# A change to a kernel

A Trainium2 kernel in raw Bass. Each change is traced through the code before it is run; then its result is given, and at the end why.

## The inputs

From the reference program:

~~~python
kernel_name = 'mk_adaln_d1_jaxref_r4_e992a8'
~~~

The reference program's inputs, by name, type and shape:

~~~text
L0_attn_x: float32 [2, 2048, 256]
L0_attn_Wq: float32 [256, 256]
L0_attn_bq: float32 [256]
L0_attn_Wk: float32 [256, 256]
L0_attn_bk: float32 [256]
L0_attn_Wv: float32 [256, 256]
L0_attn_bv: float32 [256]
L0_attn_Wo: float32 [256, 256]
L0_attn_bo: float32 [256]
L0_ffn_norm_gamma: float32 [256]
L0_ffn_slot_norm_gamma: float32 [256]
L0_ffn_slot_embeds: float32 [8, 128, 256]
L0_ffn_w1: float32 [8, 256, 1024]
L0_ffn_b1: float32 [8, 1024]
L0_ffn_w2: float32 [8, 1024, 256]
L0_ffn_b2: float32 [8, 256]
L0_c: float32 [2, 256]
L0_wmod: float32 [256, 1536]
~~~

## The kernel

This version passes the check below. Parts that the changes do not touch are left out, as marked.

~~~python
from contextlib import ExitStack
import concourse.bass as bass
from concourse import mybir
F32 = mybir.dt.float32
BF16 = mybir.dt.bfloat16
FP16 = mybir.dt.float16
I32 = mybir.dt.int32
U32 = mybir.dt.uint32
ALU = mybir.AluOpType
ACT = mybir.ActivationFunctionType
AX = mybir.AxisListType
P = 128
LN_EPS = 1e-5
GATE_MIN = 0.25
NORM_MIN = 1e-12
# ... lines 16 to 18 left out
    def next(self):
        self.n += 1
        return self.base + self.n
class Area:
    def __init__(self, whole, start=0):
        self.whole, self.at = whole, start
    def take(self, shape, dtype=F32):
        size = 1
        for s in shape:
            size *= s
        words = size if dtype in (F32, I32, U32) else (size + 1) // 2
        ap = self.whole[:, self.at:self.at + words]
        self.at += words
        assert self.at <= self.whole.shape[1], "area is full"
        if dtype != F32:
            ap = ap.bitcast(dtype)
        names = "abcd"[:len(shape)]
        sizes = dict(zip(names[1:], shape[1:]))
        return ap.rearrange(f"p ({' '.join(names)}) -> p {' '.join(names)}", **sizes) if len(shape) > 1 else ap
# ... lines 38 to 45 left out
def adaln_block(nc, x, Wq, bq, Wk, bk, Wv, bv, Wo, bo, gamma, slot_gamma, slot_embeds,
                w1, b1, w2, b2, c, wmod, out):
    B, L, D = x.shape
    E, S, _ = slot_embeds.shape
    HID = w1.shape[2]
    H = 16
    DH = D // H
    U = int(0.6 * 512)
    M = E * S
    NT = L // P
    DC = D // P
    HC = HID // P
    SCALE = 1.0 / DH ** 0.5
    RMS = D ** 0.5
    HALF = L // 2
    G = 4
    GW = G * P
    NG = NT // G
    TERMS = 6 * DH
    UP = U + 1
    CH = (U + P - 1) // P
    PAIRS = H // 2
    ROUNDS = 16
    LARGEST, FINITE = 3, 3.4028234663852886e38
    KBAR = HALF
    K1 = KBAR + 8
    SLOTS = 5
    UNITS = [(g, kind, cc) for g in range(NG) for kind, cc in
             ((("q", 0), ("q", 1), ("k", 0), ("k", 1)),
              (("k", 0), ("d", 0), ("q", 0), ("k", 1), ("d", 1), ("q", 1)))[g % 2]]
    NU = len(UNITS)
    MEAN_AT = 13
    opens = lambda u: u == 0 or UNITS[u - 1][0] < UNITS[u][0]
    LAST_FIRST_HALF = max(u for u in range(NU) if UNITS[u][2] == 0)
    K2 = K1 + HALF
# ... lines 81 to 92 stand in the diff
        def sem(name):
            return ctx.enter_context(nc.semaphore(name))
        PS = ctx.enter_context(nc.psum_tensor("psum", [P, 8, 512], F32))
        X = sb("x_res", [P, B, NT, D])
        Wqs, Wks, Wvs, Wos = (sb(n, [P, DC, D]) for n in ("Wq_sb", "Wk_sb", "Wv_sb", "Wo_sb"))
# ... lines 98 to 104 stand in the diff
        SNT = sb("slots_T", [P, DC, M])
        b1s = sb("b1_cols", [P, E, HC])
        identF = sb("identF", [P, P])
        identB = sb("identB", [P, P], BF16)
        onesB = sb("onesB", [P, P], BF16)
        below = sb("below", [P, P], BF16)
        same_head = sb("same_head", [P, P], BF16)
        iota = sb("iota", [P, UP], FP16)
        qidx = sb("qidx", [P, NT, 2], BF16)
        hcol = sb("hcol", [P, H])
        idx_rows = sb("idx_rows", [P, 2], BF16)
        stat6 = sb("stat6", [P, NT, 6])
        mv = sb("mean_var", [P, NT, 2])
        rs_v, rs_y, rs_a = sb("rs_v", [P, NT]), sb("rs_y", [P, NT]), sb("rs_a", [P, NT])
        rstd = sb("rstd", [P, NT])
        rms = sb("rms", [P, NT])
        ss = sb("sumsq", [P, NT])
# ... lines 122 to 131 left out
            return XN1[:, (g * DC + cc) * 2 + j // 2, (j % 2) * P:(j % 2 + 1) * P]
        onesF = sb("onesF", [P, P])
# ... lines 134 to 139 stand in the diff
        SMX = a.take([H, NT])
# ... lines 141 to 158 stand in the diff
        OS = a.take([CH * P])
        QS = a.take([2, UP], BF16)
        SK = a.take([2, NT, TERMS + 6], BF16)
        PX = a.take([4, 2, UP])
        OR = a.take([CH, DH + 1])
# ... lines 164 to 193 left out
        KS = [a.take([2056], BF16) for _ in range(2)]
# ... lines 195 to 213 left out
        a = Area(work)
# ... lines 215 to 217 left out
        EO = sb("expert_out", [P, E, D])
        zeros = EO[:].rearrange("p e d -> p (e d)")
# ... lines 220 to 232 stand in the diff
        xhat_ready, xT_ready, hT_ready = sem("xhat_ready"), sem("xT_ready"), sem("hT_ready")
        qk_ready, part1_ready, resid_ready = sem("qk_ready"), sem("part1_ready"), sem("resid_ready")
        part2_ready, parts_ready, hd_ready = sem("part2_ready"), sem("parts_ready"), sem("hdiff_ready")
        parts_out = [sem(f"parts_out{i}") for i in range(SLOTS)]
# ... lines 237 to 240 left out
        hbar_ready, kbar_ready, kbarp_ready, kbar_out = sem("hbar_ready"), sem("kbar_ready"), sem("kbarp_ready"), sem("kbar_out")
        kq_in = [sem(f"kq_in{i}") for i in range(2)]
# ... lines 243 to 258 left out
        xh2_ready, h2_ready, ss_ready = sem("xh2_ready"), sem("h2_ready"), sem("ss_ready")
# ... lines 260 to 270 left out
        x_v = x.rearrange("b (t p) d -> b p t d", p=P)
        out_v = out.rearrange("b (t p) d -> b t p d", p=P)
        rowv = lambda v: v.rearrange("(a d) -> a d", a=1).to_broadcast([P, D])
# ... lines 274 to 308 stand in the diff
                dram = q_parts[b] if kind == "q" else k_parts[b]
                sp.wait_ge(parts_ready, b * NU + u + 1)
                sp.dma_start(dram[:, cc * P:(cc + 1) * P, col:col + GW].rearrange("r p n -> p r n"),
                             SPL[:, u % SLOTS]).then_inc(parts_out[u % SLOTS], 16)
                if u == MEAN_AT + 2:
                    sp.wait_ge(kbarp_ready, b + 1)
                    for cc in range(DC):
                        sp.dma_start(k_parts[b][:, :, KBAR:K1].rearrange("r (c p) n -> p c r n", p=P)[:, cc], kbp[:, cc],
                                     allow_slow_non_contiguous=True).then_inc(kbar_out, 16)
            def head_to_sbuf(b, i, par):
                h0 = i * (2 * DH) + par * DH
                sp.wait_ge(base_ready, b * (H * NT) + i * 32 + (par + 1) * NT)
                at = 0
                for n in (3, 2, 1):
                    sp.dma_start(KS[par][at:at + n * DH, 0:K1 + HALF], k_parts[b][0:n, bass.ds(h0, DH), 0:K1 + HALF]).then_inc(kq_in[par], 16)
                    at += n * DH
                at = 0
                for r, n in ((0, 3), (1, 2), (2, 1)):
                    for k in range(n):
                        sp.dma_start(QS1[par][at:at + DH, :], q_parts[b][r, bass.ds(h0, DH), :]).then_inc(kq_in[par], 16)
                        at += DH
            def first_heads(b):
                for k in range(SLOTS):
                    sp.wait_ge(parts_out[k], 16 * (NU // SLOTS) * (b + 1))
                sp.wait_ge(kbar_out, 32 * (b + 1))
                for par in range(2):
                    head_to_sbuf(b, 0, par)
# ... lines 336 to 339 left out
            def queries_to_sbuf(b, g):
                col = (g // 2) * GW + (g % 2) * HALF
                if g == 3:
                    sp.wait_ge(qnT_ready, b * NT + G)
                for cc in range(DC):
                    sp.dma_start(QG[:, g % 3, cc], q_parts[b][:, cc * P:(cc + 1) * P, col:col + GW].rearrange("r p n -> p r n")).then_inc(qg_in[g % 3], 16)
            def attention_keys(b):
                sp.wait_ge(pads_ready, 3 * (b + 1))
                with sp.Fori(0, PAIRS) as i:
                    for par in range(2):
                        h0 = i * (2 * DH) + par * DH
                        sp.wait_ge(k2_used, b * H + i * 2 + (par + 1))
                        at = 0
                        for n in (3, 2, 1):
                            sp.dma_start(K2S[par][at:at + n * DH, :], k_parts[b][0:n, bass.ds(h0, DH), K1:KW]).then_inc(k2_in[par], 16)
# ... lines 355 to 359 left out
            def first_rows(b):
                for k in range(2):
                    sp.wait_ge(scattered[k], (b + 1) * PAIRS * CH * 16)
                for t in range((4, 2)[b]):
                    head_rows(b, t)
            def weights(b):
                sp.wait_ge(oT_used, B * H)
                for k in range(2):
                    sp.wait_ge(scattered[k], B * PAIRS * CH * 16)
# ... lines 369 to 371 left out
                for e in range(E):
# ... lines 373 to 380 left out
                    sp.dma_start(B2, b2[e:e + 1, :].to_broadcast([P, D])).then_inc(w2_in, 16)
            def results(b):
                with sp.Fori(0, NT // 2) as i:
                    for par in range(2):
                        sp.wait_ge(y_done, b * NT + i * 2 + (par + 3))
# ... lines 386 to 392 stand in the diff
            for u in range(NU):
                parts_to_dram(1, u)
                if u == share(G + 1)[-1]:
                    queries_to_sbuf(0, 3)
            attention_keys(0)
            first_heads(1)
# ... lines 399 to 401 left out
            sp.wait_ge(base_ready, 2 * NT + B * H * NT)
# ... lines 403 to 412 left out
            for par in range(2):
                sp.wait_ge(y_out[par], B * (NT // 2) * 16)
            sp.wait_ge(zero_out, 64)
        @block.gpsimd
# ... lines 417 to 423 stand in the diff
            g.memset(identF[:], 0.0)
            g.memset(identB[:], 0.0)
            g.memset(selh, 0.0)
# ... lines 427 to 433 left out
            sv = selh[0:H].rearrange("p (a c) -> p a c", c=H)
            g.affine_select(out=sv, in_=sv, compare_op=ALU.not_equal, fill=1.0, base=0, pattern=[[0, P // H], [-1, H]], channel_multiplier=1)
            g.iota(tmpI[:, 0:UP], pattern=[[1, UP]], base=0, channel_multiplier=0)
# ... lines 437 to 442 stand in the diff
                for k in range(3):
                    last = g.memset(steps[:, q, k:k + 1], (k + 1) << (29 - 2 * q) if q < 15 else (0, 1, 1)[k])
            last.then_inc(steps_ready, 1)
            def hdiff(b, i):
                pool.wait_ge(hT_ready, b * 8 + (2 * i + 2) * DC)
                if i:
                    pool.wait_ge(qk_ready, b * NU + NU // 2)
                for cc in range(DC):
                    g.tensor_tensor(HD[:, cc].rearrange("p (a n) -> p a n", a=2), hT(2 * i + 1, cc), hT(2 * i, cc), ALU.subtract).then_inc(hd_ready, 1)
            def third_part(b, u):
                pool.wait_ge(part2_ready, b * NU + u + 1)
                g.tensor_tensor(SPL[:, u % SLOTS, 2], R1[:, u % 3], SPL[:, u % SLOTS, 1], ALU.subtract).then_inc(parts_ready, 1)
                if u % 10 == 0:
                    hdiff(b, u // 10)
            def normalised(b, k):
                pool.wait_ge(xT_ready, b * 8 + (k - 1) * 2)
                for j in range(G):
                    t = (k // 2) * G + (k % 2) * (NT // 2) + j
                    last = g.tensor_scalar(XH[:, k % 2, j], X[:, b, t], mv[:, t, 0:1], rstd[:, t:t + 1], ALU.subtract, ALU.mult)
                last.then_inc(xhat_ready, 1)
            def value_bias(b, t):
                tt = token_tile(t)
# ... lines 465 to 470 stand in the diff
                g.tensor_tensor(X[:, b], X[:, b], gated[:].rearrange("p (o d) -> p o d", o=1).to_broadcast([P, NT, D]), ALU.add).then_inc(x_biased, 1)
            def shifts(b):
# ... lines 473 to 491 left out
            def attend(b):
                pool.wait_ge(v_done, NT * (b + 1))
                pool.wait_ge(v_ones, 1)
                def build(i, par, n):
# ... lines 496 to 499 left out
                    g.tensor_copy(Vh[:, par, :, 0:DH + 1], V[:, :, bass.ds(h, 1)].rearrange("p t o r -> p t (o r)")).then_inc(vh_ready, 1)
# ... lines 501 to 508 left out
                pool.wait_ge(zero_out, 64)
# ... lines 510 to 517 left out
            def experts(b):
# ... lines 519 to 525 left out
                def shift1(e, n):
                    g.tensor_tensor(E1[:, NT // 2:NT], LS[:, NT // 2:NT, bass.ds((e + n) * S, S)],
                                    MXR[:, bass.ds((e + n) * S, S)].rearrange("p (o s) -> p o s", o=1).to_broadcast([P, NT // 2, S]),
                                    ALU.subtract).then_inc(shift1_ready, 1)
                shift1(0, 0)
                pool.wait_ge(mxr_ready, 2 * b + 2)
                with pool.Fori(0, E - 1) as e:
# ... lines 533 to 541 stand in the diff
            for k in range(2):
                normalised(1, k)
            shifts(0)
            normalised(1, 2)
            for u in range(NU):
# ... lines 547 to 549 left out
            pool.wait_ge(qk_ready, B * NU)
# ... lines 551 to 560 left out
            experts(1)
# ... lines 562 to 580 stand in the diff
                    act.wait_ge(xT_ready, b * 8 + g * 2 + cc + 1)
                    s.activation(hT(g, cc), PS[:, cc].rearrange("p (a n) -> p a n", a=2), ACT.Identity, bias=modC[:, 0, cc, b:b + 1],
                                 scale=modC[:, 1, cc, b:b + 1], accum_out=HB[:, cc, g:g + 1]).then_inc(hT_ready, 1)
            def first_part(b, u):
                g, kind, cc = UNITS[u]
                act.wait_ge(qk_ready, b * NU + u + 1)
                act.wait_ge(parts_out[u % SLOTS], 16 * (b * (NU // SLOTS) + u // SLOTS))
                bias = {"q": bqc[:, cc:cc + 1], "k": bkc[:, cc:cc + 1], "d": 0.0}[kind]
                s.activation(SPL[:, u % SLOTS, 0], PS[:, 2 + u % 3], ACT.Identity, bias=bias).then_inc(part1_ready, 1)
                if g < NG - 1 and opens(u):
                    take_tokens(b, g + 1)
            def second_part(b, u):
                act.wait_ge(resid_ready, b * NU + u + 1)
                s.activation(SPL[:, u % SLOTS, 1], R1[:, u % 3], ACT.Identity).then_inc(part2_ready, 1)
            def take_values(b, t):
                act.wait_ge(v_ready, b * NT + t + 1)
                s.activation(V[:, token_tile(t), :, 0:DH], PS[:, t % 2, 0:D].rearrange("p (h d) -> p h d", h=H), ACT.Identity).then_inc(v_copied, 1)
            def take_natural(b, t):
                act.wait_ge(qnT_ready, b * NT + t + 1)
                s.activation(QN[:, token_tile(t)].rearrange("p r d -> p (r d)"), PS[:, 5].bitcast(BF16)[:, 0:3 * D], ACT.Identity).then_inc(qn_ready, 1)
            def maxima(b):
                with act.Fori(0, PAIRS) as i:
                    n = 0
                    for par in range(2):
                        for t in range(NT + 1):
# ... lines 606 to 609 left out
                            else:
                                s.activation(SMN[:, bass.ds(i * 2 + par, 1)].rearrange("p o t -> p (o t)"), PS[:, 2 * (n % 2), 0:NT], ACT.Identity).then_inc(relu_done, 1)
                            n += 1
            def attend(b):
                def take_queries(i, par, n):
                    act.wait_ge(gathered, b * H + i * 2 + (n + 3))
                    s.activation(QS[0:TERMS + 5, par, 0:U], PS[0:TERMS + 5, 4, 0:U], ACT.Identity).then_inc(qs_ready, 1)
# ... lines 617 to 650 left out
            def experts(b):
# ... lines 652 to 691 left out
                def combine_exp(i, par, n):
                    t = i * 2 + n
                    s.activation(E2[:, par], LS[:, t] if isinstance(t, int) else row(LS, t), ACT.Exp, bias=nrm[:, bass.ds(t, 1)],
                                 accum_out=z2[:, bass.ds(t, 1)]).then_inc(e2_ready, 1)
                def combine_turned(i, par):
                    act.wait_ge(e2x_ready, b * NT + i * 2 + (par + 1))
                    act.wait_ge(y_ready, b * NT + i * 2 + (par + 1))
                    s.activation(E2T[:, par].rearrange("p e n -> p (e n)"), PS[:, 2 * par:2 * par + 2].rearrange("p a n -> p (a n)"), ACT.Identity).then_inc(e2T_ready, 1)
# ... lines 700 to 713 left out
                else:
                    with act.Fori(0, NT // 2 - 1) as i:
                        for par in range(2):
                            combine_turned(i, par)
# ... lines 718 to 729 stand in the diff
            maxima(0)
# ... lines 731 to 749 left out
        @block.vector
# ... lines 751 to 758 stand in the diff
                dve.wait_ge(vstep, vs.next())
                v.tensor_tensor(a_, a_, y_, ALU.add).then_inc(vstep, 1)
                dve.wait_ge(vstep, vs.next())
                v.reciprocal(a_, a_).then_inc(vstep, 1)
                dve.wait_ge(vstep, vs.next())
                v.tensor_scalar(out_, a_, 2.0 * mult, None, ALU.mult).then_inc(vstep, 1)
                dve.wait_ge(vstep, vs.next())
            dve.wait_ge(sil_ready, 1)
            v.tensor_scalar(ce, ce, 1.0, None, ALU.add).then_inc(vstep, 1)
            dve.wait_ge(vstep, vs.next())
# ... lines 769 to 787 stand in the diff
                    last.then_inc(vstep, 1)
                vs = Count(vs.base + vs.n + NT // 4)
                dve.wait_ge(vstep, vs.base)
                for t in range(NT):
                    last = v.bn_aggr(mv[:, t], stat6[:, t])
                last.then_inc(vstep, 1)
                dve.wait_ge(vstep, vs.next())
# ... lines 795 to 827 stand in the diff
                g, kind, cc = UNITS[u]
                dve.wait_ge(part1_ready, b * NU + u + 1)
                if u > 2:
                    dve.wait_ge(parts_ready, b * NU + u - 2)
                if kind == "d":
                    v.tensor_tensor(R1[:, u % 3], PS[:, 2 + u % 3], SPL[:, u % SLOTS, 0], ALU.subtract).then_inc(resid_ready, 1)
                else:
                    bcol = (bqc, bkc)[kind == "k"][:, cc:cc + 1]
                    v.scalar_tensor_tensor(out=R1[:, u % 3], in0=PS[:, 2 + u % 3], scalar=bcol, in1=SPL[:, u % SLOTS, 0], op0=ALU.add, op1=ALU.subtract).then_inc(resid_ready, 1)
            def second_part(b, u):
                dve.wait_ge(resid_ready, b * NU + u + 1)
                v.tensor_copy(SPL[:, u % SLOTS, 1], R1[:, u % 3]).then_inc(part2_ready, 1)
            def gate(bb, k):
                row_ = modR[:, bb, k]
                v.tensor_scalar(sign, row_, 0.0, 2.0, ALU.is_ge, ALU.mult).then_inc(vstep, 1)
                dve.wait_ge(vstep, vs.next())
                v.scalar_tensor_tensor(out=row_, in0=row_, scalar=-1.0, in1=row_, op0=ALU.mult, op1=ALU.max).then_inc(vstep, 1)
                dve.wait_ge(vstep, vs.next())
                v.tensor_scalar(row_, row_, GATE_MIN, None, ALU.max).then_inc(vstep, 1)
                dve.wait_ge(vstep, vs.next())
                v.scalar_tensor_tensor(out=row_, in0=sign, scalar=-1.0, in1=row_, op0=ALU.add, op1=ALU.mult).then_inc(vstep, 1)
                dve.wait_ge(vstep, vs.next())
            def mean_hidden(b):
                dve.wait_ge(hT_ready, 8 * (b + 1))
                v.tensor_reduce(hbar, HB, AX.X, ALU.add).then_inc(vstep, 1)
                dve.wait_ge(vstep, vs.next())
                v.tensor_scalar(hbar, hbar, 1.0 / L, None, ALU.mult).then_inc(hbar_ready, 1)
            def mean_key_parts(b):
                dve.wait_ge(kbar_ready, b + 1)
                v.tensor_tensor(kb, PS[:, 0, 0:DC], bkc[:], ALU.add).then_inc(vstep, 1)
# ... lines 858 to 886 left out
            def add_heads(b, t, i=0):
                xt = X[:, b, t] if isinstance(i, int) else row(X[:, b], i * 2 + t)
                at = stat6[:, t] if isinstance(i, int) else row(stat6[:], i * 2 + t)
# ... lines 890 to 982 left out
            def attend(b):
# ... lines 984 to 990 left out
                def build(i, par, n):
# ... lines 992 to 996 left out
                    v.tensor_copy(SK[:, par, :, TERMS:TERMS + 3], NM[:, :, bass.ds(h, 1)].rearrange("p t o r -> p t (o r)")).then_inc(sk_ready, 1)
                def indices(i, par, n):
                    dve.wait_ge(idx_ready, b * H + i * 2 + (n + 1))
                    dve.wait_ge(scattered[par], b * (PAIRS * CH * 16) + (i * (CH * 16) + (n // 2) * CH * 16))
                    v.tensor_scalar(IDX[:, par], PS[:, 7, CH * P:CH * P + CH], hcol[:, bass.ds(i * 2 + n, 1)], None, ALU.add).then_inc(idx_used, 1)
# ... lines 1002 to 1004 left out
                def finish(i, par, n):
                    dve.wait_ge(oT_ready, b * H + i * 2 + (n + 1))
                    v.tensor_reduce(OR, PS[:, 7, 0:CH * P].rearrange("p (j g d) -> p j d g", g=4, d=32)[:, :, 0:DH + 1], AX.X, ALU.add).then_inc(oT_used, 1)
                    dve.wait_ge(oT_used, b * H + i * 2 + (n + 1))
                    v.reciprocal(ORr, OR[:, :, DH]).then_inc(vstep, 1)
                    dve.wait_ge(vstep, vs.next() if b else i * 2 + (vs.base + vs.n + n + 1))
                    v.tensor_tensor(ON[:, par], OR[:, :, 0:DH], ORr.rearrange("p (j o) -> p j o", o=1).to_broadcast([P, CH, DH]), ALU.mult).then_inc(on_ready, 1)
# ... lines 1012 to 1022 left out
                for par in range(2):
                    v.tensor_copy(SK[:, par, :, TERMS + 3:TERMS + 5], qidx[:])
# ... lines 1025 to 1030 stand in the diff
                if b == 1:
                    spread(0)
# ... lines 1033 to 1048 left out
            def experts(b):
                nonlocal vs
                def xn_tile(i, par, n):
                    t = i * 2 + n
                    v.scalar_tensor_tensor(out=XS[:, par], in0=XN[:, t] if isinstance(t, int) else row(XN, t), scalar=rms[:, bass.ds(t, 1)], in1=gamB[:],
                                           op0=ALU.mult, op1=ALU.mult).then_inc(xs_ready, 1)
# ... lines 1055 to 1136 left out
                def result(i, par, step):
                    t = i * 2 + par
                    dve.wait_ge(e2_ready, b * NT + i * 2 + (par + 1))
                    v.reciprocal(rz2[:, bass.ds(t, 1)], z2[:, bass.ds(t, 1)]).then_inc(vstep, 1)
# ... lines 1141 to 1144 left out
                    v.scalar_tensor_tensor(out=Y[:, par], in0=PS[:, 4 + par, 0:D], scalar=rz2[:, bass.ds(t, 1)], in1=row(X[:, b], t), op0=ALU.mult, op1=ALU.add).then_inc(y_done, 1)
# ... lines 1146 to 1152 left out
                else:
                    n0 = vs.base + vs.n
                    with dve.Fori(0, NT // 2) as i:
# ... lines 1156 to 1168 stand in the diff
            deviations(1)
            v.memset(rs_a[:], 0.0).then_inc(ln1_ready, 2)
# ... lines 1171 to 1180 left out
        def _(pe):
            mm, tr = nc.tensor.matmul, nc.tensor.transpose
# ... lines 1183 to 1191 left out
            pe.sem_inc(x1_done, 2)
            pe.sem_inc(lg_copied, 2)
# ... lines 1194 to 1211 stand in the diff
                for cc in range(DC):
                    for j in range(G):
                        last = tr(PS[:, cc, j * P:(j + 1) * P], XH[:, g % 2, j, cc * P:(cc + 1) * P], identF[:])
# ... lines 1215 to 1222 left out
            def unit(b, u):
                g, kind, co = UNITS[u]
# ... lines 1225 to 1228 left out
                if u > 2:
                    pe.wait_ge(resid_ready, b * NU + u - 2)
                W = Wqs if kind == "q" else Wks
                out_ = PS[:, 2 + u % 3]
                for cc in range(DC):
                    if kind == "d":
                        last = mm(out_, W[:, cc, co * P:(co + 1) * P], HD[:, cc], start=(cc == 0), stop=(cc == DC - 1))
# ... lines 1236 to 1241 stand in the diff
                    mean_key(b)
            def value_tile(b, t):
                if t > 1:
                    pe.wait_ge(v_copied, b * NT + t - 1)
                for cc in range(DC):
                    last = mm(PS[:, t % 2, 0:D], hT_tile(t // G, cc, t % G), Wvs[:, cc], start=(cc == 0), stop=(cc == DC - 1))
                last.then_inc(v_ready, 1)
            def natural(b, t):
# ... lines 1250 to 1254 left out
                for r in range(3):
                    for cc in range(DC):
                        last = tr(PS[:, 5].bitcast(BF16)[:, r * D + cc * P:r * D + (cc + 1) * P], QG[:, g % 3, cc, r, j * P:(j + 1) * P], identB[:])
                last.then_inc(qnT_ready, 1)
            def maxima(b):
                def differences(i, par, t):
                    n = par * (NT + 1) + t
                    par %= 2
                    if t == 0:
                        pe.wait_ge(kq_in[par], b * (PAIRS * 144) + i * 144 + (144 if n < 34 else 288))
                    pe.wait_ge(relu_done, b * (H * 17) + i * 34 + (n + 1))
                    if t < NT:
                        for k in range(2):
                            last = mm(PS[:, 2 * (n % 2) + k], QS1[par][0:TERMS, t * P:(t + 1) * P], KS[par][0:TERMS, k * 512:(k + 1) * 512], start=True, stop=True)
                    else:
                        for tt in range(NT):
                            last = mm(PS[:, 2 * (n % 2), tt:tt + 1], QS1[par][0:TERMS, tt * P:(tt + 1) * P], KS[par][0:TERMS, KBAR:KBAR + 1], start=True, stop=True)
# ... lines 1272 to 1424 left out
            def experts(b):
# ... lines 1426 to 1522 left out
                pe.wait_ge(e2T_ready, b * NT + NT - 2)
                turn_weights(NT // 2 - 1, 1, 1)
# ... lines 1525 to 1533 stand in the diff
            pe.wait_ge(v_copied, NT)
            maxima(0)
            select(0)
            pe.wait_ge(resid_ready, B * NU)
            pe.wait_ge(kbarp_ready, B)
# ... lines 1539 to 1542 left out
            pe.wait_ge(v_copied, B * NT)
            pe.wait_ge(qn_ready, B * NT)
# ... lines 1545 to 1569 left out
~~~

## The check

Each version is built for the chip and then run in the instruction-level simulator with its race detector on. The run must end, and the outputs must be finite and agree with the reference within bounds. A version can fail by a data race, a semaphore race, a deadlock, NaN or inf, wrong values, a read of memory that it has not written, or a refusal by the build. The simulator fills memory that was never written with NaN and refuses most reads of bytes that still belong to an earlier tile.

## Change 1, to the kernel above

~~~diff
--- before.py
+++ after.py
@@ -81,12 +81,13 @@
     KW = K2 + HALF
     share = lambda q: range(q * NU // ROUNDS, (q + 1) * NU // ROUNDS)
     tiles_of_head = lambda h: () if h < 2 else (h - 2,) if h < H - 2 else (NT - 4 + 2 * (h % 2), NT - 3 + 2 * (h % 2))
+    group_tiles = lambda g: range((g // 2) * G + (g % 2) * (NT // 2), (g // 2) * G + (g % 2) * (NT // 2) + G)
     token_tile = lambda t: (t // G // 2) * G + (t // G % 2) * (NT // 2) + t % G
     assert (B, L, D, S, HID, NT * H) == (2, 2048, 256, P, 1024, 256) and UP % 2 == 0
     q_parts = [nc.dram_tensor(f"q_parts{b}", [3, D, L], BF16).ap() for b in range(B)]
     k_parts = [nc.dram_tensor(f"k_parts{b}", [3, D, KW], BF16).ap() for b in range(B)]
     heads_out = [nc.dram_tensor(f"heads_out{b}", [L * H, DH], F32).ap() for b in range(B)]
-    mod_dram = nc.dram_tensor("mod_rows", [B, 6 * D], F32).ap()
+    mod_dram = nc.dram_tensor("mod_rows", [B, 4 * D], F32).ap()
     with ExitStack() as ctx:
         def sb(name, shape, dt=F32):
             return ctx.enter_context(nc.sbuf_tensor(name, shape, dt))
@@ -98,7 +99,7 @@
         WoG = sb("Wo_gated", [P, DC, D])
         boG = sb("bo_gated", [P, D])
         bqc, bkc = sb("bq_col", [P, DC]), sb("bk_col", [P, DC])
-        bqB, bvB, boB = (sb(n, [P, D]) for n in ("bq_row", "bv_row", "bo_row"))
+        bvB, boB = (sb(n, [P, D]) for n in ("bv_row", "bo_row"))
         gamB = sb("gamma_row", [P, D])
         modC = sb("mod_cols", [P, 2, DC, B])
         modR = sb("mod_rows_sb", [P, B, 4, D])
@@ -134,6 +135,7 @@
         big = sb("big_area", [P, NT * M])
         a = Area(big)
         V = a.take([NT, H, DH + 1])
+        values_end = a.at
         QN = a.take([NT, 3, D], BF16)
         late = a.at
         OH = a.take([2, NT, UP], BF16)
@@ -141,18 +143,18 @@
         SMN = a.take([H, NT])
         QG = Area(big, late).take([3, DC, 3, GW], BF16)
         LS = Area(big).take([NT, M])
-        sqS = Area(big).take([E, D])
-        work = sb("work_area", [P, 12160])
-        a = Area(work)
+        a = Area(big, values_end)
         wmods = a.take([DC, 6 * D])
         cT = a.take([DC, B])
         ce = a.take([DC, B])
         silT = a.take([DC, B])
-        modrow = a.take([6 * D])
+        modrow = a.take([4 * D])
         slotN = a.take([E, D])
         slotG = a.take([D])
         tmpI = a.take([512], I32)
         selh = a.take([P])
+        sqS = a.take([E, D])
+        work = sb("work_area", [P, 12160])
         a = Area(work)
         K2S = [a.take([L], BF16) for _ in range(2)]
         Vh = a.take([2, NT, 32])
@@ -220,13 +222,16 @@
         cmc = sb("slot_max_col", [P, E])
         rz1 = sb("rz1", [P, 1])
         nrm, z2, rz2 = (sb(n, [P, NT]) for n in ("nrm", "z2", "rz2"))
-        cond_in = sem("condition_in")
-        params_in, mod_out, mod_in = sem("params_in"), sem("mod_out"), sem("mod_in")
-        x_in = [sem(f"x_in{b}") for b in range(B)]
+        cond_in, mods_in, more_mods_in = sem("condition_in"), sem("col_mods_in"), sem("row_mods_in")
+        qk_in, v_in, slots_in, late_in = sem("qk_weights_in"), sem("v_weights_in"), sem("slots_in"), sem("late_params_in")
+        mod_out, mod_in, modc_ready = sem("mod_out"), sem("mod_in"), sem("mod_cols_ready")
+        x_in = [sem(f"x_in{g}") for g in range(NG)]
+        x1_in = sem("x1_in")
+        early_var, early_sqrt = sem("early_var"), sem("early_sqrt")
         zero_out = sem("zero_out")
         vstep, pstep = sem("vector_step"), sem("pool_step")
         consts_ready, sil_ready, mod_ready, mod_done = sem("consts_ready"), sem("sil_ready"), sem("mod_ready"), sem("mod_done")
-        sn_ready, snT_ready, snT_done, setup_done = sem("sn_ready"), sem("snT_ready"), sem("snT_done"), sem("setup_done")
+        sn_ready, snT_ready, snT_done = sem("sn_ready"), sem("snT_ready"), sem("snT_done")
         var_ready, sqrt_done = sem("var_ready"), sem("sqrt_done")
         zeros_ready = sem("zeros_ready")
         vector_held, pool_held = sem("vector_held"), sem("pool_held")
@@ -274,35 +279,47 @@
         heads_rows = [h.rearrange("(t p h) d -> t p (h d)", p=P, h=H) for h in heads_out]
         @block.sync
         def _(sp):
+            wmod_v = wmod.rearrange("(c p) n -> p c n", p=P)
+            def tokens(g):
+                at = group_tiles(g)[0]
+                sp.dma_start(X[:, 0, at:at + G], x_v[0][:, at:at + G]).then_inc(x_in[g], 16)
+            def weights_in(dst, src, landed):
+                sp.dma_start(dst, src.rearrange("(c p) n -> p c n", p=P)).then_inc(landed, 16)
             for k in range(B):
                 sp.dma_start(cT[:, :, k], c[k].rearrange("(c p) -> p c", p=P), allow_slow_non_contiguous=True).then_inc(cond_in, 16)
-            sp.dma_start(wmods, wmod.rearrange("(c p) n -> p c n", p=P)).then_inc(cond_in, 16)
-            sp.dma_start(X[:, 0], x_v[0]).then_inc(x_in[0], 16)
-            sp.dma_start(slotN, slot_embeds.rearrange("e s d -> s e d")).then_inc(params_in, 16)
-            for dst, src in ((Wqs, Wq), (Wks, Wk), (Wvs, Wv), (Wos, Wo)):
-                sp.dma_start(dst[:], src.rearrange("(c p) n -> p c n", p=P)).then_inc(params_in, 16)
+            sp.dma_start(wmods[:, :, 0:2 * D], wmod_v[:, :, 0:2 * D]).then_inc(mods_in, 16)
+            tokens(0)
+            weights_in(Wqs[:], Wq, qk_in)
+            weights_in(Wks[:], Wk, qk_in)
             for dst, src in ((bqc, bq), (bkc, bk)):
-                sp.dma_start(dst[:], src.rearrange("(c p) -> p c", p=P), allow_slow_non_contiguous=True).then_inc(params_in, 16)
-            for dst, src in ((bqB[:], bq), (bvB[:], bv), (boB[:], bo), (gamB[:], gamma), (slotG, slot_gamma)):
-                sp.dma_start(dst, rowv(src)).then_inc(params_in, 16)
-            sp.dma_start(b1s[:], b1.rearrange("e (j p) -> p e j", p=P), allow_slow_non_contiguous=True).then_inc(params_in, 16)
-            sp.wait_ge(mod_done, 1)
-            sp.dma_start(mod_dram, modrow[0:B, :]).then_inc(mod_out, 16)
-            sp.wait_ge(mod_out, 16)
-            for k in range(2):
+                sp.dma_start(dst[:], src.rearrange("(c p) -> p c", p=P), allow_slow_non_contiguous=True).then_inc(qk_in, 16)
+            tokens(1)
+            tokens(2)
+            sp.dma_start(wmods[:, :, 2 * D:], wmod_v[:, :, 2 * D:]).then_inc(more_mods_in, 16)
+            tokens(3)
+            sp.dma_start(slotN, slot_embeds.rearrange("e s d -> s e d")).then_inc(slots_in, 16)
+            sp.dma_start(slotG, rowv(slot_gamma)).then_inc(slots_in, 16)
+            weights_in(Wvs[:], Wv, v_in)
+            sp.dma_start(bvB[:], rowv(bv)).then_inc(v_in, 16)
+            def mod_rows_out():
+                sp.wait_ge(mod_done, 1)
+                sp.dma_start(mod_dram, modrow[0:B, :]).then_inc(mod_out, 16)
+            def mod_rows_in():
+                sp.wait_ge(mod_out, 16)
                 for b in range(B):
-                    sp.dma_start(modC[:, k, :, b], mod_dram[b, k * D:(k + 1) * D].rearrange("(c p) -> p c", p=P),
-                                 allow_slow_non_contiguous=True).then_inc(mod_in, 16)
-            for b in range(B):
-                sp.dma_start(modR[:, b].rearrange("p k d -> p (k d)"),
-                             mod_dram[b:b + 1, 2 * D:6 * D].to_broadcast([P, 4 * D])).then_inc(mod_in, 16)
-            for b in range(1, B):
-                sp.dma_start(X[:, b], x_v[b]).then_inc(x_in[b], 16)
-            sp.wait_ge(zeros_ready, 1)
-            for b in range(B):
-                hz = heads_out[b].rearrange("(p j) d -> p (j d)", p=P)
-                for k in range(2):
-                    sp.dma_start(hz[:, k * 2048:(k + 1) * 2048], zeros).then_inc(zero_out, 16)
+                    sp.dma_start(modR[:, b].rearrange("p k d -> p (k d)"), mod_dram[b:b + 1, :].to_broadcast([P, 4 * D])).then_inc(mod_in, 16)
+            def late_params():
+                weights_in(Wos[:], Wo, late_in)
+                for dst, src in ((boB[:], bo), (gamB[:], gamma)):
+                    sp.dma_start(dst, rowv(src)).then_inc(late_in, 16)
+            def expert_bias():
+                sp.dma_start(b1s[:], b1.rearrange("e (j p) -> p e j", p=P), allow_slow_non_contiguous=True).then_inc(late_in, 16)
+            def zero_rows():
+                sp.wait_ge(zeros_ready, 1)
+                for b in range(B):
+                    hz = heads_out[b].rearrange("(p j) d -> p (j d)", p=P)
+                    for k in range(2):
+                        sp.dma_start(hz[:, k * 2048:(k + 1) * 2048], zeros).then_inc(zero_out, 16)
             def parts_to_dram(b, u):
                 g, kind, cc = UNITS[u]
                 col = (g // 2) * GW + {"q": (g % 2) * HALF, "k": (K1, K2)[g % 2], "d": 0}[kind]
@@ -386,7 +403,25 @@
                         sp.dma_start(row0(out_v[b], i * 2 + par), Y[:, par]).then_inc(y_out[par], 16)
             for u in range(NU):
                 parts_to_dram(0, u)
-            first_heads(0)
+                if u == 3:
+                    mod_rows_out()
+                if u == 5:
+                    mod_rows_in()
+                if u == 7:
+                    late_params()
+                if u in (8, 9, 10, 11):
+                    at = (u - 8) * G
+                    sp.dma_start(X[:, 1, at:at + G], x_v[1][:, at:at + G]).then_inc(x1_in, 16)
+                if u == LAST_FIRST_HALF:
+                    for k in range(SLOTS):
+                        sp.wait_ge(parts_out[k], 16 * ((u - k) // SLOTS + 1))
+                    sp.wait_ge(kbar_out, 32)
+                    head_to_sbuf(0, 0, 0)
+            head_to_sbuf(0, 0, 1)
+            for k in range(SLOTS):
+                sp.wait_ge(parts_out[k], 16 * (NU // SLOTS))
+            zero_rows()
+            expert_bias()
             other_heads(0)
             for g in range(3):
                 queries_to_sbuf(0, g)
@@ -417,7 +452,6 @@
         def _(pool):
             g = nc.gpsimd
             ps = Count()
-            g.memset(zeros, 0.0).then_inc(zeros_ready, 1)
             g.memset(onesB[:], 1.0)
             g.memset(onesF[:], 1.0)
             g.memset(XN1[:, :, D:D + 1], 1.0)
@@ -437,6 +471,7 @@
             g.iota(tmpI[:, UP:UP + NT], pattern=[[P * H, NT]], base=0, channel_multiplier=0)
             g.iota(tmpI[:, UP + NT:UP + 2 * NT], pattern=[[0, NT]], base=0, channel_multiplier=H)
             g.iota(tmpI[:, UP + 2 * NT:UP + 3 * NT], pattern=[[1, H]], base=0, channel_multiplier=0).then_inc(consts_ready, 1)
+            g.memset(zeros, 0.0).then_inc(zeros_ready, 1)
             g.memset(steps[:], 0).then_inc(pstep, 1)
             pool.wait_ge(pstep, ps.next())
             for q in range(ROUNDS):
@@ -465,6 +500,8 @@
                 pool.wait_ge(v_copied, b * NT + t + 1)
                 g.tensor_tensor(V[:, tt, :, 0:DH], V[:, tt, :, 0:DH], bvB[:].rearrange("p (h d) -> p h d", h=H), ALU.add).then_inc(v_done, 1)
             def output_bias(b):
+                if b:
+                    pool.wait_ge(late_in, 64)
                 gated = (boB, boG)[b]
                 g.tensor_tensor(gated[:], boB[:], modR[:, b, 0], ALU.mult).then_inc(boG_ready, 1)
                 pool.wait_ge(boG_ready, B - b)
@@ -533,9 +570,9 @@
                     pool.wait_ge(sl_ready, b * E + e + 1)
                     pool.sem_inc(pool_held, 1)
                     shift1(e, 1)
-            pool.wait_ge(setup_done, 1)
             for u in range(NU):
                 third_part(0, u)
+            pool.wait_ge(v_in, 32)
             for t in range(NT):
                 value_bias(0, t)
             pool.wait_ge(ln1_ready, 2)
@@ -562,19 +599,27 @@
         @block.scalar
         def _(act):
             s = nc.scalar
-            act.wait_ge(cond_in, 48)
+            act.wait_ge(cond_in, 32)
             s.activation(ce, cT, ACT.Exp, scale=-1.0).then_inc(sil_ready, 1)
-            act.wait_ge(params_in, 13 * 16)
-            for e in range(E):
-                last = s.activation(sqS[:, e], slotN[:, e], ACT.Square, accum_out=ss[:, e:e + 1])
-            last.then_inc(ss_ready, 1)
-            act.wait_ge(var_ready, 1)
-            s.activation(rs_y[:], rs_v[:], ACT.Sqrt).then_inc(sqrt_done, 1)
-            for k in range(4):
+            def first_deviations():
+                act.wait_ge(early_var, 1)
+                s.activation(rs_y[:, 0:G], rs_v[:, 0:G], ACT.Sqrt).then_inc(early_sqrt, 1)
+            def other_deviations():
+                act.wait_ge(var_ready, 1)
+                s.activation(rs_y[:, G:], rs_v[:, G:], ACT.Sqrt).then_inc(sqrt_done, 1)
+            def slot_squares():
+                act.wait_ge(slots_in, 32)
+                for e in range(E):
+                    last = s.activation(sqS[:, e], slotN[:, e], ACT.Square, accum_out=ss[:, e:e + 1])
+                last.then_inc(ss_ready, 1)
+            def slot_roots():
+                act.wait_ge(var_ready, 2)
+                s.activation(rs_y[:], rs_v[:], ACT.Sqrt).then_inc(sqrt_done, 1)
+            def take_slots(k):
                 act.wait_ge(snT_ready, k + 1)
-                s.activation(SNT[:, k // 2, (k % 2) * 512:(k % 2) * 512 + 512], PS[:, 4 + k], ACT.Identity).then_inc(snT_done, 1)
+                s.activation(SNT[:, k // 2, (k % 2) * 512:(k % 2) * 512 + 512], PS[:, 5 + k % 3], ACT.Identity).then_inc(snT_done, 1)
             def deviations(b):
-                act.wait_ge(var_ready, 2 + b)
+                act.wait_ge(var_ready, 3)
                 s.activation(rs_y[:], rs_v[:], ACT.Sqrt).then_inc(sqrt_done, 1)
             def take_tokens(b, g):
                 for cc in range(DC):
@@ -718,12 +763,18 @@
                             combine_exp(i, par, par + 2)
                 for par in range(2):
                     combine_turned(NT // 2 - 1, par)
-            deviations(0)
-            act.wait_ge(mod_in, 16 * 6)
-            act.wait_ge(setup_done, 1)
+            first_deviations()
+            act.wait_ge(modc_ready, 1)
+            other_deviations()
             take_tokens(0, 0)
             for u in range(NU):
                 first_part(0, u)
+                if u == 3:
+                    slot_squares()
+                if u == 6:
+                    slot_roots()
+                if 11 <= u < 15:
+                    take_slots(u - 11)
             for t in range(NT):
                 take_values(0, t)
             deviations(1)
@@ -751,8 +802,8 @@
         def _(dve):
             v = nc.vector
             vs = Count()
-            def refine(n, out_, mult):
-                a_, y_, v_ = rs_a[:, 0:n], rs_y[:, 0:n], rs_v[:, 0:n]
+            def refine(n, out_, mult, at=0):
+                a_, y_, v_ = rs_a[:, at:n], rs_y[:, at:n], rs_v[:, at:n]
                 v.reciprocal(a_, y_).then_inc(vstep, 1)
                 dve.wait_ge(vstep, vs.next())
                 v.tensor_tensor(a_, a_, v_, ALU.mult).then_inc(vstep, 1)
@@ -769,19 +820,32 @@
             v.reciprocal(ce, ce).then_inc(vstep, 1)
             dve.wait_ge(vstep, vs.next())
             v.tensor_tensor(silT, cT, ce, ALU.mult).then_inc(sil_ready, 1)
-            dve.wait_ge(mod_ready, 1)
-            v.tensor_copy(modrow[0:B, :], PS[0:B, 0:3].rearrange("p a n -> p (a n)")).then_inc(mod_done, 1)
-            dve.wait_ge(consts_ready, 1)
-            v.tensor_copy(iota[:], tmpI[:, 0:UP])
-            v.tensor_copy(qidx[:, :, 0], tmpI[:, UP:UP + NT])
-            v.tensor_copy(qidx[:, :, 1], tmpI[:, UP + NT:UP + 2 * NT])
-            v.tensor_copy(hcol[:], tmpI[:, UP + 2 * NT:UP + 3 * NT])
-            dve.wait_ge(mod_ready, 2)
-            v.tensor_copy(same_head[:], PS[:, 3, 0:P]).then_inc(vstep, 1)
-            dve.wait_ge(vstep, vs.next())
+            def mod_columns():
+                dve.wait_ge(mod_ready, 1)
+                v.tensor_copy(modC[:, 0], PS[:, 5, 0:DC * B].rearrange("p (c k) -> p c k", c=DC))
+                v.tensor_scalar(modC[:, 1], PS[:, 5, DC * B:2 * DC * B].rearrange("p (c k) -> p c k", c=DC), 1.0, None, ALU.add).then_inc(modc_ready, 1)
+            def constants():
+                v.tensor_copy(iota[:], tmpI[:, 0:UP])
+                v.tensor_copy(qidx[:, :, 0], tmpI[:, UP:UP + NT])
+                v.tensor_copy(qidx[:, :, 1], tmpI[:, UP + NT:UP + 2 * NT])
+                v.tensor_copy(hcol[:], tmpI[:, UP + 2 * NT:UP + 3 * NT])
+                v.tensor_copy(same_head[:], PS[:, 5, P:2 * P]).then_inc(modc_ready, 1)
+            def first_moments(tiles, ready):
+                for t in tiles:
+                    last = v.bn_stats(stat6[:, t], X[:, 0, t])
+                last.then_inc(vstep, 1)
+                dve.wait_ge(vstep, vs.next())
+                for t in tiles:
+                    last = v.bn_aggr(mv[:, t], stat6[:, t])
+                last.then_inc(vstep, 1)
+                dve.wait_ge(vstep, vs.next())
+                if ready:
+                    at = 0 if ready is early_var else G
+                    end = G if ready is early_var else NT
+                    v.tensor_scalar(rs_v[:, at:end], mv[:, at:end, 1], LN_EPS, None, ALU.add).then_inc(ready, 1)
             def moments(b):
                 nonlocal vs
-                dve.wait_ge(x_in[b], 16)
+                dve.wait_ge(x1_in, 64)
                 with dve.Fori(0, NT // 4) as i:
                     for j in range(4):
                         last = v.bn_stats(row(stat6[:], i * 4 + j), row(X[:, b], i * 4 + j))
@@ -795,33 +859,29 @@
             def variances(b):
                 v.tensor_scalar(rs_v[:], mv[:, :, 1], LN_EPS, None, ALU.add).then_inc(var_ready, 1)
             def deviations(b):
-                dve.wait_ge(sqrt_done, 2 + b)
+                dve.wait_ge(sqrt_done, 3)
                 refine(NT, rstd[:], 1.0)
-            moments(0)
-            dve.wait_ge(ss_ready, 1)
-            v.memset(rs_v[:], 1.0).then_inc(vstep, 1)
-            dve.wait_ge(vstep, vs.next())
-            v.tensor_scalar(rs_v[:, 0:E], ss[:, 0:E], NORM_MIN * NORM_MIN, None, ALU.max).then_inc(var_ready, 1)
-            dve.wait_ge(sqrt_done, 1)
-            refine(E, rms[:, 0:E], RMS)
-            for e in range(E):
-                last = v.scalar_tensor_tensor(out=slotN[:, e], in0=slotN[:, e], scalar=rms[:, e:e + 1], in1=slotG, op0=ALU.mult, op1=ALU.mult)
-            last.then_inc(sn_ready, 1)
-            variances(0)
-            deviations(0)
-            dve.wait_ge(mod_in, 16 * 6)
-            v.tensor_scalar(modC[:, 1], modC[:, 1], 1.0, None, ALU.add)
-            v.tensor_scalar(modR[:, :, 2], modR[:, :, 2], 1.0, None, ALU.add).then_inc(vstep, 1)
-            dve.wait_ge(vstep, vs.next())
-            dve.wait_ge(snT_done, 4)
-            dve.wait_ge(mod_out, 16)
-            v.memset(rs_a[:], 0.0).then_inc(setup_done, 1)
+            def slot_spread():
+                dve.wait_ge(ss_ready, 1)
+                v.tensor_scalar(rs_v[:, 0:E], ss[:, 0:E], NORM_MIN * NORM_MIN, None, ALU.max).then_inc(var_ready, 1)
+            def slot_rows():
+                dve.wait_ge(sqrt_done, 2)
+                refine(E, rms[:, 0:E], RMS)
+                for e in range(E):
+                    last = v.scalar_tensor_tensor(out=slotN[:, e], in0=slotN[:, e], scalar=rms[:, e:e + 1], in1=slotG, op0=ALU.mult, op1=ALU.mult)
+                last.then_inc(sn_ready, 1)
+            def row_mods():
+                dve.wait_ge(mod_ready, 3)
+                v.tensor_copy(modrow[0:B, 0:512], PS[0:B, 6])
+                v.tensor_copy(modrow[0:B, 512:1024], PS[0:B, 7]).then_inc(mod_done, 1)
+            def row_scales():
+                dve.wait_ge(mod_in, 32)
+                v.tensor_scalar(modR[:, :, 2], modR[:, :, 2], 1.0, None, ALU.add)
             v.memset(V[:, :, :, DH:DH + 1].rearrange("p t h o -> p (t h) o"), 1.0).then_inc(v_ones, 1)
             def normalised(g):
                 if g > 1:
                     dve.wait_ge(xT_ready, (g - 1) * 2)
-                for j in range(G):
-                    t = (g // 2) * G + (g % 2) * (NT // 2) + j
+                for j, t in enumerate(group_tiles(g)):
                     last = v.tensor_scalar(XH[:, g % 2, j], X[:, 0, t], mv[:, t, 0:1], rstd[:, t:t + 1], ALU.subtract, ALU.mult)
                 last.then_inc(xhat_ready, 1)
             def residual(b, u):
@@ -1025,6 +1085,7 @@
                 for par in range(2):
                     build(0, par, par)
                     onehot(0, par, par)
+                dve.wait_ge(late_in, 64)
                 for cc in range(DC):
                     last = v.tensor_tensor(WoG[:, cc], Wos[:, cc], modR[:, b, 0], ALU.mult)
                 last.then_inc(wog_ready, 1)
@@ -1156,13 +1217,33 @@
                         for par in range(2):
                             result(i, par, i * 2 + (n0 + par + 1))
                     vs = Count(n0 + NT)
+            dve.wait_ge(x_in[0], 16)
+            first_moments(group_tiles(0), early_var)
+            mod_columns()
+            dve.wait_ge(early_sqrt, 1)
+            refine(G, rstd[:, 0:G], 1.0)
             normalised(0)
+            for g in range(1, NG):
+                dve.wait_ge(x_in[g], 16)
+                first_moments(group_tiles(g), var_ready if g == NG - 1 else None)
+            dve.wait_ge(consts_ready, 1)
+            dve.wait_ge(mod_ready, 2)
+            constants()
+            dve.wait_ge(sqrt_done, 1)
+            refine(NT, rstd[:, G:], 1.0, G)
             for u in range(NU):
-                if opens(u):
-                    if UNITS[u][0] < NG - 1:
-                        normalised(UNITS[u][0] + 1)
-                    gate(UNITS[u][0] // 2, 3 * (UNITS[u][0] % 2))
+                if opens(u) and UNITS[u][0] < NG - 1:
+                    normalised(UNITS[u][0] + 1)
                 split_units(0, range(u, u + 1))
+                if u == 3:
+                    row_mods()
+                if u == 5:
+                    slot_spread()
+                if u == 8:
+                    slot_rows()
+                    row_scales()
+                if u in (11, 12, 15, 16):
+                    gate(u // 15, 3 * (u % 4 == 0))
             second_part(0, NU - 1)
             moments(1)
             variances(1)
@@ -1194,18 +1275,31 @@
             pe.sem_inc(y_ready, 2)
             pe.sem_inc(y_done, 2)
             pe.wait_ge(sil_ready, 2)
-            for k in range(3):
-                for cc in range(DC):
-                    last = mm(PS[0:B, k], silT[:, cc], wmods[:, cc, k * 512:(k + 1) * 512], start=(cc == 0), stop=(cc == DC - 1))
+            pe.wait_ge(mods_in, 16)
+            for k in range(2):
+                for co in range(DC):
+                    for cc in range(DC):
+                        last = mm(PS[:, 5, (k * DC + co) * B:(k * DC + co + 1) * B], wmods[:, cc, k * D + co * P:k * D + (co + 1) * P], silT[:, cc], start=(cc == 0), stop=(cc == DC - 1))
             last.then_inc(mod_ready, 1)
             pe.wait_ge(consts_ready, 1)
-            mm(PS[:, 3, 0:P], selh[0:H], selh[0:H], start=True, stop=True).then_inc(mod_ready, 1)
-            pe.wait_ge(sn_ready, 1)
-            for k in range(4):
-                for j in range(4):
-                    last = tr(PS[:, 4 + k, j * P:(j + 1) * P], slotN[:, (k % 2) * 4 + j, (k // 2) * P:(k // 2 + 1) * P], identF[:])
-                last.then_inc(snT_ready, 1)
-            pe.wait_ge(setup_done, 1)
+            pe.wait_ge(modc_ready, 1)
+            mm(PS[:, 5, P:2 * P], selh[0:H], selh[0:H], start=True, stop=True).then_inc(mod_ready, 1)
+            def row_mods():
+                pe.wait_ge(more_mods_in, 16)
+                for k in range(2):
+                    for cc in range(DC):
+                        last = mm(PS[0:B, 6 + k], silT[:, cc], wmods[:, cc, (k + 1) * 512:(k + 2) * 512], start=(cc == 0), stop=(cc == DC - 1))
+                last.then_inc(mod_ready, 1)
+            def turn_slots():
+                pe.wait_ge(sn_ready, 1)
+                pe.wait_ge(modc_ready, 2)
+                pe.wait_ge(mod_done, 1)
+                for k in range(4):
+                    if k == 3:
+                        pe.wait_ge(snT_done, 1)
+                    for j in range(4):
+                        last = tr(PS[:, 5 + k % 3, j * P:(j + 1) * P], slotN[:, (k % 2) * 4 + j, (k // 2) * P:(k // 2 + 1) * P], identF[:])
+                    last.then_inc(snT_ready, 1)
             def turn_tokens(b, g):
                 pe.wait_ge(xhat_ready, b * 4 + g + 1)
                 pe.wait_ge(hT_ready, b * 8 + g * 2)
@@ -1236,6 +1330,10 @@
                     else:
                         last = mm(out_.rearrange("p (a n) -> p a n", a=2), W[:, cc, co * P:(co + 1) * P], hT(g, cc), start=(cc == 0), stop=(cc == DC - 1))
                 last.then_inc(qk_ready, 1)
+                if b == 0 and u == 3:
+                    row_mods()
+                if b == 0 and u == 10:
+                    turn_slots()
                 if g < NG - 1 and opens(u):
                     turn_tokens(b, g + 1)
                 if u == MEAN_AT:
@@ -1525,9 +1623,12 @@
                 mix(NT // 2 - 1, 0)
                 mix(NT // 2 - 1, 1)
             turn_tokens(0, 0)
+            pe.wait_ge(qk_in, 64)
             for u in range(NU):
                 unit(0, u)
             pe.wait_ge(kbarp_ready, 1)
+            pe.wait_ge(v_in, 32)
+            pe.wait_ge(snT_done, 4)
             for t in range(NT):
                 value_tile(0, t)
             pe.wait_ge(resid_ready, NU)
~~~

### Trace

1. Inventory, in diff order.
   - Helper `group_tiles`. `mod_dram` shrinks to `[B, 4 * D]`. `bqB` goes.
   - The setup tiles (`wmods` … `sqS`) move from `work` into `big`, after `V`.
   - Semaphores: `params_in` and `setup_done` go. `mods_in`, `more_mods_in`, `qk_in`, `v_in`, `slots_in`, `late_in`, `modc_ready`, `x1_in`, `early_var` and `early_sqrt` come, and `x_in` is now per group.
   - SP: loads are split, and work is threaded into the `parts_to_dram` loop at u = 3, 5, 7, 8–11 and 16.
   - Pool: the `zeros` memset moves; `late_in` and `v_in` waits are added.
   - ACT: `first_deviations`, `other_deviations`, `slot_squares` (u = 3), `slot_roots` (u = 6), `take_slots` (u = 11–14).
   - DVE: `mod_columns`, `constants`, `first_moments`, `slot_spread` (u = 5), `slot_rows` and `row_scales` (u = 8), `row_mods` (u = 3), gates at 11, 12, 15, 16; a `late_in` wait in `attend`.
   - PE: column mods and `same_head` in bank 5, `row_mods` in banks 6–7 after unit 3, `turn_slots` in banks 5, 6, 7, 5 after unit 10; `qk_in`, `v_in` and `snT_done` waits.

2. Units. g = 0 and 2 have 4 each, g = 1 and 3 have 6 each, so NU = 20. The groups open at u = 0, 4, 10, 14. cc = 0 occurs last at u = 16, so `LAST_FIRST_HALF` = 16.

3. Space in `big` (NT*M = 16384 words). `V` is 16*16*17 = 4352. Then `wmods` 3072 → 7424, three 4-word tiles → 7436, `modrow` → 8460, `slotN` → 10508, `slotG` → 10764, `tmpI` → 11276, `selh` → 11404, `sqS` → 13452. It fits. Could the `V` memset hit a setup tile? No: they start at `values_end`. `QG` (10496–15104) does overlap `slotN`'s end through `sqS`, but SP writes it only after all 20 units' `parts_out` waits, and the last of those units follow the setup reads in each engine's program.

4. Column mods. `PS[:, 5, (k * DC + co) * B:...]` gives columns 0–3 for shift and 4–7 for scale. `modC[:, 0]` reads 0:4 as (c k), and `modC[:, 1]` adds 1. Each group in the bank closes before the next starts, and the Trainium skill's PSUM page says a first matmul clears bits, not data, so earlier columns survive. `same_head` goes to columns 128–255 after `modc_ready` 1, so PE and DVE do not meet in bank 5.

5. First statistics. `first_moments(group_tiles(0), early_var)` fills `rs_v[:, 0:4]`; ACT takes the roots after `early_var`; DVE refines after `early_sqrt`. Groups 1–3 cover tiles 8–11, 4–7 and 12–15, so `rs_v[:, 4:16]` is complete when `var_ready` becomes 1. Can ACT's `other_deviations` stall DVE? DVE reaches that increment needing from the others only `sil_ready` 1, `x_in`, `early_sqrt` and `mod_ready` 1, all available. This start proceeds.

6. Parameter counts: `qk_in` 4 DMAs = 64; `v_in` 2 = 32; `slots_in` 2 = 32; `late_in` Wos, boB, gamB, b1s = 64; `mod_in` 2 = 32; `x1_in` 4 = 64. Each wait asks for the full total.

7. u = 3. PE runs unit 3, then `row_mods` into banks 6 and 7 and raises `mod_ready` to 3. DVE copies `modrow` after its own u = 3 work, `mod_done` becomes 1, and SP stores the rows. wmods columns 512–1535 are exactly the four row modulations. ACT's `slot_squares` at 3 needs only the loads. No cycle.

8. u = 5 to 8. DVE at 5 waits `ss_ready` 1, which ACT gave at 3; it raises `var_ready` to 2. ACT at 6 waits that, giving `sqrt_done` 2. DVE at 8 waits `sqrt_done` 2, then raises `sn_ready`. `row_scales` needs `mod_in` 32, issued by SP at u = 5. These links point backwards in u and do not trap.

9. u = 10 and 11. Is the reuse of bank 5 in `turn_slots` reachable? In `unit`, `last.then_inc(qk_ready, 1)` precedes `if b == 0 and u == 10: turn_slots()`. After unit 10, `qk_ready` is 11. `turn_slots` passes `sn_ready` 1, `modc_ready` 2 and `mod_done` 1, then transposes k = 0, 1, 2 into banks 5, 6, 7, raising `snT_ready` to 3. For k = 3 the code has `pe.wait_ge(snT_done, 1)`.

10. Who raises `snT_done`? Only `take_slots`, through `.then_inc(snT_done, 1)`. ACT's loop is `first_part(0, u)` and then, `if 11 <= u < 15`, `take_slots(u - 11)`. So `take_slots(0)` follows `first_part(0, 11)`, which begins with `act.wait_ge(qk_ready, b * NU + u + 1)`, that is 12. Value 12 comes from unit 11, which PE issues after `turn_slots` returns. PE waits for ACT and ACT waits for PE.

11. Could something break the cycle? ACT's u = 10 trip contains only `first_part` and perhaps `take_tokens`; it takes no slot. The TensorE page lets only weight loads move ahead of matmuls, while MATMULs keep program order, and a wait on PE's own stream stops unit 11. Some of PE's opening `sem_inc` lines are left out, but a preset of `qk_ready` would let `first_part` read PSUM before its matmul. A preset of `snT_done` would undo the meaning of `pe.wait_ge(snT_done, 4)` against exactly four `take_slots` calls. The printed counts therefore stand: `snT_done` stays 0 and `qk_ready` stays 11.

12. Remaining places. Gates: u = 11 → (0, 0), 12 → (0, 3), 15 → (1, 0), 16 → (1, 3), the former four. SP's early head at 16 asks slots 0 and 1 for 64 and slots 2–4 for 48, matching the units issued. Where `KS` and `QS1` lie against live tiles is in left-out lines. None of this is reached.

13. Weighing. The PE–ACT cycle at units 10 and 11 depends on no timing: k = 3 needs a copy that ACT schedules behind a unit PE cannot issue. No earlier fault was found in the printed lines. The forecast is a deadlock: PE held on `snT_done` ≥ 1, ACT on `qk_ready` ≥ 12, and the others starving behind them.

Verdict before the run: it deadlocks (chance of passing: 3 in 100).

### Result

The version deadlocked.

~~~text
DeadlockException: Deadlock detected!
simulate(): machine quiescent with 18 timeline(s) still parked — deadlock:
  Core 0: PE waits for ACT, ACT waits for PE.
  The program has branches, so an instruction said to be still to come may never run.
  Core 0: PE is stuck at I-8382 (Matmult, kernel.py:1301): snT_done (Sem126) is 0 and must be >= 1. ACT I-1367 (Activation, kernel.py:620) would add 1, but comes 4 instructions after I-1360, where ACT is stuck; 3 more instructions would add to it.
  Core 0: ACT is stuck at I-1360 (Activation, kernel.py:627): xT_r
~~~

## Trying a fix

Step 10 found the cycle: PE I-8382 needs `snT_done` 1, given by ACT I-1367. The message, cut at `xT_r`, parks ACT one wait earlier than step 10 says, at I-1360 in `take_tokens(0, 3)`; `turn_tokens` follows `turn_slots`. Only turn k = 3 must move behind unit 11.

~~~diff
--- before.py
+++ after.py
@@ -1291,9 +1291,9 @@
                         last = mm(PS[0:B, 6 + k], silT[:, cc], wmods[:, cc, (k + 1) * 512:(k + 2) * 512], start=(cc == 0), stop=(cc == DC - 1))
                 last.then_inc(mod_ready, 1)
-            def turn_slots():
+            def turn_slots(turns):
                 pe.wait_ge(sn_ready, 1)
                 pe.wait_ge(modc_ready, 2)
                 pe.wait_ge(mod_done, 1)
-                for k in range(4):
+                for k in turns:
                     if k == 3:
                         pe.wait_ge(snT_done, 1)
@@ -1334,5 +1334,7 @@
                     row_mods()
                 if b == 0 and u == 10:
-                    turn_slots()
+                    turn_slots(range(3))
+                if b == 0 and u == 12:
+                    turn_slots(range(3, 4))
                 if g < NG - 1 and opens(u):
                     turn_tokens(b, g + 1)
~~~

After three transposed banks PE goes on to `turn_tokens(0, 3)` and unit 11, so ACT reaches `take_slots(0)` before k = 3 needs it after unit 12. `take_slots(3)` at u = 14 finds `snT_ready` 4, and the totals stay at 4. The remaining risk is a fault hidden until now: the early `head_to_sbuf(0, 0, 0)` at u = 16 writes `KS` and `QS1`, whose neighbours and the preset of `base_ready` are in left-out lines. Chance of passing: 72 in 100.

The patched version failed with a data race.

~~~text
RaceCondition: Single-core race (core 0)
WRITE(work_area) without proper synchronization with prior op READ(work_area) which is DVE instruction #148, but this WRITE is only synchronized with DVE instructions through #147. The current op is SDMA packets on HWDGE queue of SP (qSPDynamicHW) engines 0,1,2,3,4,5,6,7,8,9,10,11,12,13,14,15 (#48 on engine 0).
Prior Instruction I-3689 : DVE TensorTensor wait:S[parts_ready]>=16 out=[dt.float32@work_area_set+6144:[[12160, 128], [1, 512]]] in=[dt.float32@psum_set+1024:[[4096, 128], [1, 512]], dt.bfloat16@work_area_set+20720:[[24320, 128], [1, 512]]] op=AluOpType.subtract  update:S[resid_ready]++1
[cut]
~~~

### A second try, on top of the first

The deadlock is gone; the run now shows a fault it hid. DVE I-3689 waits for `parts_ready` 16 and reads bank 2, so it is `residual(0, 18)`: `R1[:, 0]` goes to word 6144, and `SPL[:, 3, 0]` is read at bf16 20720, word 10360. The racing write is SP's packet #48. By the printed order of SP's DMAs it belongs to `head_to_sbuf(0, 0, 0)` at u = 16, where only `parts_ready` 17 is known. `KS` and `QS1` likely reuse the `SPL` slots, which units 17 to 19 still need. The same slip follows the loop: `head_to_sbuf(0, 0, 1)` precedes the final `parts_out` waits. Both loads must follow every store; `first_heads(0)` supplies those waits and the one on `kbar_out`.

~~~diff
--- before.py
+++ after.py
@@ -413,12 +413,5 @@
                     at = (u - 8) * G
                     sp.dma_start(X[:, 1, at:at + G], x_v[1][:, at:at + G]).then_inc(x1_in, 16)
-                if u == LAST_FIRST_HALF:
-                    for k in range(SLOTS):
-                        sp.wait_ge(parts_out[k], 16 * ((u - k) // SLOTS + 1))
-                    sp.wait_ge(kbar_out, 32)
-                    head_to_sbuf(0, 0, 0)
-            head_to_sbuf(0, 0, 1)
-            for k in range(SLOTS):
-                sp.wait_ge(parts_out[k], 16 * (NU // SLOTS))
+            first_heads(0)
             zero_rows()
             expert_bias()
~~~

Five waits for 64 on `parts_out` order both head loads after all 20 stores, and through `parts_ready` after the DVE, ACT and Pool work on `SPL`. The kernel before the change loaded the heads at this point, so nothing new can wait in a circle. The split setup loads, `zero_rows` and `expert_bias` stay as changed. What remains is an untested overlap in `big` or a value fault in the parts not yet reached. Chance of passing: 77 in 100.

The patched version passed the check.

The version with both tries applied passed; it was not run on a chip. Together they cure both faults. The last gives up the first head's early load; that its keys had to move too was not shown. `LAST_FIRST_HALF` is left unused. The second try guessed that `KS` and `QS1` lie over `SPL`: the message shows only that a write issued by SP meets bytes that unit 18 reads, and where the two tiles start is in left-out lines. "The same slip follows the loop" and "Both loads must follow every store" were not shown for `head_to_sbuf(0, 0, 1)` either, so the patch may order more than is needed. "ACT one wait earlier" in the first try is wrong: both waits of `take_tokens(0, 3)` stand before step 10's.

## Why change 1 failed

The first fault rests on a rule that the code supplies: two in-order streams, each waiting for an increment that the other issues later, never move. Before the change the slot transposes finished ahead of the unit loop, and PE needed no `snT_done` inside it. The Trainium skill's TensorE page keeps MATMULs in program order, so a chip would likely hang too (not run).

The second fault has another rule: a DMA may write reused bytes only after the last use of their old contents, read or write, and a wait on a count orders only the work behind the increments counted. The waits at u = 16 cover the units issued so far, not units 17 to 19, which still use the `SPL` slots. Before the change, `first_heads(0)` stood after the whole loop and waited for every store.

The trace in hindsight. The forecast was right, and steps 9 and 10 decided it through PE's `snT_done` wait, but the ACT end was misplaced.

Step 13: "ACT on `qk_ready` ≥ 12" is false. ACT stops earlier, in `take_tokens(0, 3)` at u = 10, on `xT_ready` ≥ 7. Step 10's cycle through unit 11 is real in the code but lies behind that stop. Step 11's "perhaps `take_tokens`" left the reached wait unexamined, although step 2 had listed 10 as an opening unit.

The result settles the doubt about a preset of `snT_done`: it was 0; the message does not give `qk_ready`. The remarks on the left-out opening `sem_inc` lines were conjecture. Step 1 is also wrong in a detail that bears on nothing: `sqS` did not come from `work`, since the removed line `sqS = Area(big).take([E, D])` had it in `big` already.

Step 12 counted the early head's waits rightly, but did not ask which units were still to come. It left the place of `KS` and `QS1` open, and the race of the second run lay at that load. The patched version, without the early load, passed.

To carry over. When work with a cross-engine wait is inserted into a loop, check where it stands against later calls of the same trip, such as `turn_tokens`, and find the first wait at which the partner engine stops before its increment. When a load moves into a loop, check also that its waits cover the last use of the old contents of the bytes it writes, uses in later trips included.
